# A change to a kernel

A Trainium2 kernel in raw Bass. Each change is traced through the code before it is run; then its result is given, and at the end why.

## The kernel

This version passes the check below. Parts that the changes do not touch are left out, as marked.

~~~python
from contextlib import ExitStack
import concourse.bass as bass
from concourse import mybir
from concourse.alu_op_type import AluOpType as ALU
P = 128
F32 = mybir.dt.float32
BF16 = mybir.dt.bfloat16
I32 = mybir.dt.int32
U32 = mybir.dt.uint32
ACT = mybir.ActivationFunctionType
AX_X = mybir.AxisListType.X
LN_EPS = 1e-5
def adaln_moe_kernel(nc, x, ids, w1, b1, w2, b2, gamma, beta, router_w,
                     expert_gate, expert_up, expert_down, shared_gate, shared_up, shared_down, out):
    B, S, H = x.shape
    L, _, A = w1.shape
    E, _, FF = expert_gate.shape
    K2 = FF // P
    T = B * S
    assert S == P and H == P and K2 == 2
    GROUPS = 2
    GB = B // GROUPS
    OVER = (T - P) // P
    TILES = E + OVER
    NO, RES = H, H + 1
    ROW = 2 * H + 1
    SEGMENTS = [(0, 3), (3, 6), (6, B)]
    NO_TOKEN = 4 * T
    slots = nc.dram_tensor("slots", (TILES * P, ROW), F32, kind="Internal").ap()
    out_rows = out.rearrange("b s h -> (b s) h")
    with ExitStack() as ctx:
        def sb(name, shape, dt=F32):
            return ctx.enter_context(nc.sbuf_tensor(name, shape, dt))
        def sem(name):
            return ctx.enter_context(nc.semaphore(name))
        bank = [ctx.enter_context(nc.psum_tensor(f"bank{i}", [P, 512], F32)) for i in range(8)]
        ident = sb("ident", [P, P])
        tri = sb("tri", [P, P], BF16)
        ones = sb("ones", [P, P], BF16)
        rev = sb("rev", [P, E])
        before = sb("before", [E, E], BF16)
        behind = sb("behind", [1, E], BF16)
        thresholds = sb("thresholds", [E, OVER])
        bounds = sb("bounds", [1, OVER, E - 1])
        warm = sb("warm", [P, P], BF16)
        lang_no = sb("lang_no", [P, 1])
        empty_row = sb("empty_row", [P, ROW])
        x_tok = sb("x_tok", [P, B, H])
# ... lines 49 to 52 left out
        gamma_rows = sb("gamma_rows", [L, H])
        beta_rows = sb("beta_rows", [L, H])
        rw_rows = sb("rw_rows", [E, H])
        gu_sh = sb("gu_sh", [P, 2, FF])
        down_sh = sb("down_sh", [P, K2, H])
        gu_ex = sb("gu_ex", [P, E, 2 * FF])
        down_ex = sb("down_ex", [P, E, K2, H])
        lang_hot = sb("lang_hot", [L, B])
        params = sb("params", [P, 3 * B + E])
# ... lines 62 to 77 left out
        hot = sb("hot", [P, B, E], BF16)
        over_k = sb("over_k", [E, OVER])
        over_n = sb("over_n", [E, 1], BF16)
        base = sb("base", [P, B])
# ... lines 82 to 87 left out
        slot = sb("slot", [P, B], U32)
        past = sb("past", [1, OVER, E - 1])
        over_ex_f = sb("over_ex_f", [1, OVER])
        over_ex = sb("over_ex", [1, OVER], I32)
        rows = sb("rows", [P, B, ROW])
        sg = sb("sg", [P, 2, 512])
        hs = sb("hs", [P, K2, T])
        slot_rows = sb("slot_rows", [P, TILES, ROW])
        exT = sb("exT", [P, 2, P])
        eg = sb("eg", [P, 2, FF])
        eh = sb("eh", [P, 3, FF])
        ehT = sb("ehT", [P, 2, K2, P])
        y = sb("y", [P, 4, H])
        x_in = [sem(f"x_in{i}") for i in range(2)]
        ids_in, b1_in, w1_in, w2_in, par_in = sem("ids_in"), sem("b1_in"), sem("w1_in"), sem("w2_in"), sem("par_in")
        sh_in, gu_in, down_in = sem("sh_in"), sem("gu_in"), sem("down_in")
        pool_const, dve_const = sem("pool_const"), sem("dve_const")
        lang_hot_done, params_ps, params_done = sem("lang_hot_done"), sem("params_ps"), sem("params_done")
# ... lines 106 to 111 left out
        route, hot_done, pos_ps, pos_read = sem("route"), sem("hot_done"), sem("pos_ps"), sem("pos_read")
        count_ps, over_n_done, shift_ps, warm_set = sem("count_ps"), sem("over_n_done"), sem("shift_ps"), sem("warm_set")
        slot_done, over_ex_done = sem("slot_done"), sem("over_ex_done")
        n_ps, scaled = sem("n_ps"), sem("scaled")
        fill, rows_out = sem("fill"), sem("rows_out")
        sg_ps, su_ps, sg_done, hs_done = sem("sg_ps"), sem("su_ps"), sem("sg_done"), sem("hs_done")
        sd_ps, r_done = sem("sd_ps"), sem("r_done")
        PIECES = [(0, 2), (2, 5), (5, 9), (9, TILES)]
        slot_in = [sem(f"slot_in{i}") for i in range(len(PIECES))]
        exT_ps, exT_done, gu_ps, eg_done = sem("exT_ps"), sem("exT_done"), sem("gu_ps"), sem("eg_done")
        eh_done, ehT_ps, ehT_done = sem("eh_done"), sem("ehT_ps"), sem("ehT_done")
        y_ps, y_done = sem("y_ps"), sem("y_done")
        y_out = [sem(f"y_out{i}") for i in range(4)]
        def piece_of(j):
            return next(i for i, (a, b) in enumerate(PIECES) if a <= j < b)
        EX_X, EX_GU, EX_H, EX_Y = (2, 5), (0, 1), (4, 7), (3, 6)
        SH_BANKS = [(4, 7), (0, 1)]
        def h_place(b):
            bk = bank[(2, 3, 6, 7)[2 * (b // GB) + b % 2]]
            at = (b % GB) // 2
            return bk[0:A, at * S:(at + 1) * S]
        def load_numbers(engine, row, n, high):
            values = []
            for i in range(0, n, 4):
                regs = [engine.alloc_register(f"{row.name}_{k}") for k in range(i, min(i + 4, n))]
                engine.reg_load(regs, row[0:1, i:i + len(regs)])
                values += [engine.snap(r, min_val=0, max_val=high) for r in regs]
            return values
        block = ctx.enter_context(nc.Block())
        @block.sync
        def _(sp):
            xr = x.rearrange("b s h -> s b h")
            sp.dma_start(x_tok[:, 0:GB, :], xr[:, 0:GB, :]).then_inc(x_in[0], 16)
            sp.dma_start(ids_sb[:], ids.rearrange("(a b) -> a b", a=1).to_broadcast([L, B])).then_inc(ids_in, 16)
            sp.dma_start(x_tok[:, GB:B, :], xr[:, GB:B, :]).then_inc(x_in[1], 16)
            sp.dma_start(b1_rows[:], b1).then_inc(b1_in, 16)
            sp.dma_start(w2_all[0:A, :, :], w2.rearrange("l a h -> a l h")).then_inc(w2_in, 16)
            sp.dma_start(w2_all[A:A + 1, :, :], b2.rearrange("(a l) h -> a l h", a=1)).then_inc(w2_in, 16)
            sp.dma_start(gamma_rows[:], gamma).then_inc(par_in, 16)
            sp.dma_start(beta_rows[:], beta).then_inc(par_in, 16)
            sp.dma_start(rw_rows[:], router_w).then_inc(par_in, 16)
            sp.dma_start(gu_sh[:, 0, :], shared_gate).then_inc(sh_in, 16)
            sp.dma_start(gu_sh[:, 1, :], shared_up).then_inc(sh_in, 16)
            sp.dma_start(down_sh[:], shared_down.rearrange("(k p) h -> p k h", p=P)).then_inc(sh_in, 16)
            sp.wait_ge(dve_const, 3)
            sp.dma_start(slots.rearrange("(j p) w -> p j w", p=P),
                         empty_row[:].unsqueeze(1).to_broadcast([P, TILES, ROW])).then_inc(fill, 16)
            sp.dma_start(gu_ex[:, :, 0:FF], expert_gate.rearrange("e d f -> d e f")).then_inc(gu_in, 16)
            sp.dma_start(gu_ex[:, :, FF:2 * FF], expert_up.rearrange("e d f -> d e f")).then_inc(gu_in, 16)
            sp.dma_start(down_ex[:], expert_down.rearrange("e (k p) h -> p e k h", p=P)).then_inc(down_in, 16)
            sp.wait_ge(rows_out, 16 * B)
            for i, (a, b) in enumerate(PIECES):
                sp.dma_start(slot_rows[:, a:b, :], slots[a * P:b * P, :].rearrange("(j p) w -> p j w", p=P)
                             ).then_inc(slot_in[i], 16)
        @block.gpsimd
        def _(pool):
            nc.gpsimd.memset(ident[:], 0.0).then_inc(pool_const, 1)
            pool.wait_ge(pool_const, 1)
            nc.gpsimd.affine_select(out=ident[:], in_=ident[:], compare_op=ALU.not_equal, fill=1.0, base=0,
                                    pattern=[[-1, P]], channel_multiplier=1).then_inc(pool_const, 1)
            nc.gpsimd.iota(lang_no[:], [[0, 1]], base=0, channel_multiplier=1,
                           allow_small_or_imprecise_dtypes=True).then_inc(pool_const, 1)
            pool.wait_ge(ids_in, 16)
            lang = load_numbers(nc.gpsimd, ids_sb, B, L - 1)
            pool.wait_ge(w1_in, 16)
            for b in range(0, B, 2):
                nc.gpsimd.tensor_copy(w1_sel[:, b:b + 1, :], w1_all[:, bass.ds(lang[b], 1), :]).then_inc(w1_even, 1)
            nc.gpsimd.memset(tri[:], 1.0).then_inc(pool_const, 1)
            nc.gpsimd.memset(before[:], float(P)).then_inc(pool_const, 1)
            pool.wait_ge(pool_const, 5)
            nc.gpsimd.affine_select(out=tri[:], in_=tri[:], compare_op=ALU.is_gt, fill=0.0, base=0,
                                    pattern=[[1, P]], channel_multiplier=-1).then_inc(pool_const, 1)
            nc.gpsimd.affine_select(out=before[:], in_=before[:], compare_op=ALU.is_gt, fill=0.0, base=0,
                                    pattern=[[1, E]], channel_multiplier=-1).then_inc(pool_const, 1)
            nc.gpsimd.iota(rev[:], [[-1, E]], base=E, channel_multiplier=0,
                           allow_small_or_imprecise_dtypes=True).then_inc(pool_const, 1)
            nc.gpsimd.iota(behind[:], [[-P, E]], base=P * (E - 1), channel_multiplier=0,
                           allow_small_or_imprecise_dtypes=True).then_inc(pool_const, 1)
            nc.gpsimd.iota(thresholds[:], [[P, OVER]], base=P, channel_multiplier=0,
                           allow_small_or_imprecise_dtypes=True).then_inc(pool_const, 1)
            nc.gpsimd.iota(bounds[:], [[P, OVER], [-P, E - 1]], base=P * (E - 2), channel_multiplier=0,
                           allow_small_or_imprecise_dtypes=True).then_inc(pool_const, 1)
            nc.gpsimd.iota(rows[:, :, NO].bitcast(I32), [[P, B]], base=0, channel_multiplier=1).then_inc(pool_const, 1)
            pool.wait_ge(pool_const, 12)
            pool.wait_ge(fill, 16)
            pool.wait_ge(slot_done, 1)
            for b in range(B):
                pool.wait_ge(scaled, b + 1)
                pool.wait_ge(r_done, b + 1)
                nc.gpsimd.indirect_dma_start(
                    out=slots, out_offset=bass.IndirectOffsetOnAxis(ap=slot[:, b:b + 1], axis=0),
                    in_=rows[:, b, :], in_offset=None).then_inc(rows_out, 16)
            for j in range(TILES):
                pool.wait_ge(slot_in[piece_of(j)], 16)
                pool.wait_ge(y_done, j + 1)
                nc.gpsimd.indirect_dma_start(
                    out=out_rows,
                    out_offset=bass.IndirectOffsetOnAxis(ap=slot_rows[:, j, NO:NO + 1].bitcast(U32), axis=0),
                    in_=y[:, j % 4, :], in_offset=None, bounds_check=T - 1, oob_is_err=False,
                ).then_inc(y_out[j % 4], 16)
            for i in range(4):
                pool.wait_ge(y_out[i], 16 * len(range(i, TILES, 4)))
        @block.tensor
        def _(pe):
            def keep_warm(n, blocks=4):
                for _ in range(n):
                    nc.tensor.matmul(bank[7][:, 0:blocks * P], warm[:], warm[:].unsqueeze(1).to_broadcast([P, blocks, P]),
                                     start=True, stop=True)
            pe.wait_ge(warm_set, 1)
            keep_warm(8)
            pe.wait_ge(pool_const, 2)
            for g in range(GROUPS):
                pe.wait_ge(x_in[g], 16)
# ... lines 225 to 242 left out
            for g in range(GROUPS):
# ... lines 244 to 246 left out
                for b in range(g * GB, (g + 1) * GB):
                    pe.wait_ge(hT_odd if b % 2 else hT_even, b // 2 + 1)
                    last = nc.tensor.matmul(bank[4 + g][:, (b % GB) * H:(b % GB + 1) * H], hT[:, b, :],
                                            w2_all[:, bass.ds(lang[b], 1), :], start=False, stop=(b % GB == GB - 1),
                                            skip_group_check=True)
                last.then_inc(v_ps, 1)
            pe.wait_ge(par_in, 48)
            pe.wait_ge(params_done, 1)
            nc.tensor.matmul(bank[0][:, 0:B], gamma_rows[:], lang_hot[:], start=True, stop=True)
            nc.tensor.matmul(bank[0][:, B:2 * B], beta_rows[:], lang_hot[:], start=True, stop=True)
            nc.tensor.transpose(bank[0][:, 3 * B:3 * B + E], rw_rows[:], ident[0:E, 0:E]).then_inc(params_ps, 1)
            keep_warm(8)
            pe.wait_ge(params_done, 2)
            def turn_z(b, at):
                pe.wait_ge(z_done, b + 1)
                return nc.tensor.transpose(at, z[:, b, :], ident[:])
            def router(g):
                for b in range(g * GB, (g + 1) * GB):
                    if b in (4, 5):
                        pe.wait_ge(nT_dve, b - 3)
                    else:
                        pe.wait_ge(nT_act, b + 1 if b < 4 else b - 1)
                    last = nc.tensor.matmul(bank[2][:, b * E:(b + 1) * E], nT[:, b, :], params[:, 3 * B:3 * B + E],
                                            start=True, stop=True)
                return last
            def shared_up(i, u):
                (a, b), k = SEGMENTS[i // K2], i % K2
                if i >= 2:
                    pe.wait_ge(hs_done, i - 1)
                nc.tensor.matmul(bank[SH_BANKS[k][u]][:, 0:(b - a) * S], gu_sh[:, u, k * P:(k + 1) * P],
                                 nT[:, a:b, :], start=True, stop=True).then_inc(su_ps if u else sg_ps, 1)
            def shared_down(s):
                pe.wait_ge(hs_done, K2 * (s + 1))
                pe.wait_ge(scaled, B)
                for b in range(*SEGMENTS[s]):
                    if b >= 2:
                        pe.wait_ge(r_done, b - 1)
                    for k in range(K2):
                        last = nc.tensor.matmul(bank[(3, 6)[b % 2]][:, 0:H], hs[:, k, b * S:(b + 1) * S],
                                                down_sh[:, k, :], start=(k == 0), stop=(k == K2 - 1))
                    last.then_inc(sd_ps, 1)
            for b in range(GB):
                keep_warm(1, 2)
                last = turn_z(b, bank[0][:, b * S:(b + 1) * S])
            last.then_inc(zT_ps, 1)
            for b in (4, 5):
                keep_warm(1, 2)
                last = turn_z(b, bank[1][:, (b - 4) * S:(b - 3) * S])
            last.then_inc(zT_ps, 1)
            keep_warm(2)
            pe.wait_ge(sh_in, 48)
# ... lines 298 to 305 left out
            for g in range(GROUPS):
                for b in range(g * GB, (g + 1) * GB):
                    last = nc.tensor.transpose(bank[3 + 3 * g][:, (b % GB) * H:(b % GB + 1) * H], nT[:, b, :], ident[:])
                last.then_inc(n_ps, 1)
            pe.wait_ge(pool_const, 12)
            pe.wait_ge(dve_const, 4)
            pe.wait_ge(hot_done, 1)
            for b in range(B):
                last = nc.tensor.matmul(bank[5][0:E, E:E + 1], hot[:, b, :], ones[:, 0:1], start=(b == 0), stop=(b == B - 1))
            last.then_inc(count_ps, 1)
            nc.tensor.matmul(bank[2][:, 0:B * E], tri[:], hot[:], start=True, stop=False, skip_group_check=True)
            for b in range(B - 1):
                last = nc.tensor.matmul(bank[2][:, (b + 1) * E:B * E], ones[:],
                                        hot[:, b:b + 1, :].to_broadcast([P, B - 1 - b, E]),
                                        start=False, stop=(b == B - 2), skip_group_check=True)
            last.then_inc(pos_ps, 1)
            shared_up(1, 0)
            pe.wait_ge(over_n_done, 1)
            nc.tensor.matmul(bank[5][:, 0:E], ones[0:1, :], behind[:], start=True, stop=False)
            nc.tensor.matmul(bank[5][:, 0:E], over_n[:].to_broadcast([E, P]), before[:],
                             start=False, stop=True).then_inc(shift_ps, 1)
            shared_up(1, 1)
            for s in range(len(SEGMENTS)):
                if s + 1 < len(SEGMENTS):
                    shared_up(K2 * (s + 1), 0)
                shared_down(s)
                if s + 1 < len(SEGMENTS):
                    shared_up(K2 * (s + 1), 1)
                    shared_up(K2 * (s + 1) + 1, 0)
                    shared_up(K2 * (s + 1) + 1, 1)
            def turn_x(j):
                pe.wait_ge(slot_in[piece_of(j)], 16)
                if j >= 2:
                    pe.wait_ge(exT_done, j - 1)
                nc.tensor.transpose(bank[EX_X[j % 2]][:, 0:P], slot_rows[:, j, 0:H], ident[:]).then_inc(exT_ps, 1)
            def gate_up(j):
                pe.wait_ge(exT_done, j + 1)
                if j >= 2:
                    pe.wait_ge(eh_done, j - 1)
                if j < E:
                    for i in range(2 * K2):
                        last = nc.tensor.matmul(bank[EX_GU[j % 2]][:, i * P:(i + 1) * P],
                                                gu_ex[:, j, i * P:(i + 1) * P], exT[:, j % 2, :], start=True, stop=True)
                else:
                    last = nc.tensor.matmul(bank[EX_GU[j % 2]][:], exT[:, j % 2, :], gu_ex[:, bass.ds(expert[j], 1), :],
                                            start=True, stop=True)
                last.then_inc(gu_ps, 1)
            def turn_h(j):
                o = j - E
                pe.wait_ge(eh_done, j + 1)
                if o >= 2:
                    pe.wait_ge(ehT_done, o - 1)
                for k in range(K2):
                    last = nc.tensor.transpose(bank[EX_H[j % 2]][:, k * P:(k + 1) * P], eh[:, j % 3, k * P:(k + 1) * P],
                                               ident[:])
                last.then_inc(ehT_ps, 1)
            def down(j):
                if j < E:
                    pe.wait_ge(eh_done, j + 1)
                else:
                    pe.wait_ge(ehT_done, j - E + 1)
                if j >= 2:
                    pe.wait_ge(y_done, j - 1)
                for k in range(K2):
                    hidden = eh[:, j % 3, k * P:(k + 1) * P] if j < E else ehT[:, j % 2, k, :]
                    last = nc.tensor.matmul(bank[EX_Y[j % 2]][:, 0:H], hidden, down_ex[:, bass.ds(expert[j], 1), k, :],
                                            start=(k == 0), stop=(k == K2 - 1))
                last.then_inc(y_ps, 1)
            expert = list(range(E))
            pe.wait_ge(over_ex_done, 1)
            expert += load_numbers(nc.tensor, over_ex, OVER, E - 1)
            keep_warm(26)
            turn_x(0)
            pe.wait_ge(gu_in, 32)
            pe.wait_ge(down_in, 16)
            pe.wait_ge(r_done, B)
            for j in range(TILES + 2):
                if j + 1 < TILES:
                    turn_x(j + 1)
                if j < TILES:
                    gate_up(j)
                if 2 <= j:
                    down(j - 2)
                if E <= j - 1 < TILES:
                    turn_h(j - 1)
        @block.scalar
        def _(act):
            act.dma_start(w1_all[:], w1.rearrange("l h a -> h l a")).then_inc(w1_in, 16)
            act.wait_ge(warm_set, 2)
            nc.scalar.activation(std[:, 0:1], eps[:], ACT.Sqrt)
            for g in range(GROUPS):
                act.wait_ge(xT_ps, g + 1)
                nc.scalar.activation(xT[:, g * GB:(g + 1) * GB, :], bank[g][:], ACT.Copy).then_inc(xT_done, 1)
            act.wait_ge(params_done, 1)
            for g in range(GROUPS):
                act.wait_ge(hT_ps, 2 * g + 1)
# ... lines 402 to 416 left out
            def gate_silu(i):
                n = (SEGMENTS[i // K2][1] - SEGMENTS[i // K2][0]) * S
                act.wait_ge(sg_ps, i + 1)
                if i >= 2:
                    act.wait_ge(hs_done, i - 1)
                nc.scalar.activation(sg[:, i % 2, 0:n], bank[SH_BANKS[i % K2][0]][:, 0:n], ACT.Silu).then_inc(sg_done, 1)
            def scale_rows(b):
                act.wait_ge(n_ps, b // GB + 1)
                nc.scalar.activation(rows[:, b, 0:H], bank[3 + 3 * (b // GB)][:, (b % GB) * H:(b % GB + 1) * H],
                                     ACT.Copy, scale=score[:, b:b + 1]).then_inc(scaled, 1)
            gate_silu(0)
            act.wait_ge(top_done, 1)
            nc.scalar.activation(half_tanh[:], top[:], ACT.Tanh, scale=0.5).then_inc(tanh_done, 1)
            act.wait_ge(score_done, 1)
            for b in range(GB):
                scale_rows(b)
            gate_silu(1)
            for b in range(GB, B):
                scale_rows(b)
            for i in range(2, K2 * len(SEGMENTS)):
                gate_silu(i)
            def x_evacuate(j):
                act.wait_ge(exT_ps, j + 1)
                if j >= 2:
                    act.wait_ge(gu_ps, j - 1)
                nc.scalar.activation(exT[:, j % 2, :], bank[EX_X[j % 2]][:, 0:P], ACT.Copy).then_inc(exT_done, 1)
            x_evacuate(0)
            for j in range(TILES):
                if j + 1 < TILES:
                    x_evacuate(j + 1)
                act.wait_ge(gu_ps, j + 1)
                if j >= 2:
                    act.wait_ge(eh_done, j - 1)
                nc.scalar.activation(eg[:, j % 2, :], bank[EX_GU[j % 2]][:, 0:FF], ACT.Silu).then_inc(eg_done, 1)
        @block.vector
        def _(dve):
            nc.vector.memset(warm[:], 0.0).then_inc(warm_set, 1)
# ... lines 454 to 456 left out
            dve.wait_ge(dve_const, 2)
            nc.vector.memset(empty_row[:, NO:NO + 1].bitcast(I32), NO_TOKEN).then_inc(dve_const, 1)
            nc.vector.memset(ones[:], 1.0).then_inc(dve_const, 1)
            dve.wait_ge(ids_in, 16)
            dve.wait_ge(pool_const, 3)
# ... lines 462 to 474 left out
            def statistics(g):
                dve.wait_ge(v_ps, g + 1)
                for b in range(g * GB, (g + 1) * GB):
                    nc.vector.bn_stats(stats[:, b, :], bank[4 + g][:, (b % GB) * H:(b % GB + 1) * H]
                                       ).then_inc(stats_done, 1)
                for b in range(g * GB, (g + 1) * GB):
                    dve.wait_ge(stats_done, b + 1)
                    nc.vector.bn_aggr(mv[:, b, :], stats[:, b, :]).then_inc(mv_done, 1)
            def normalize(g):
                dve.wait_ge(std_done, g + 1)
                nc.vector.reciprocal(rstd[:, g * GB:(g + 1) * GB], std[:, g * GB:(g + 1) * GB]).then_inc(rstd_done, 1)
                dve.wait_ge(rstd_done, g + 1)
                for b in range(g * GB, (g + 1) * GB):
                    nc.vector.tensor_scalar(z[:, b, :], bank[4 + g][:, (b % GB) * H:(b % GB + 1) * H],
                                            mv[:, b, 0:1], rstd[:, b:b + 1], ALU.subtract, ALU.mult).then_inc(z_done, 1)
            statistics(0)
            dve.wait_ge(params_ps, 2)
            nc.vector.tensor_copy(params[:, 0:2 * B], bank[0][:, 0:2 * B])
            nc.vector.tensor_copy(params[:, 3 * B:3 * B + E], bank[0][:, 3 * B:3 * B + E]).then_inc(params_done, 1)
            statistics(1)
            normalize(0)
            normalize(1)
            dve.wait_ge(params_done, 2)
            dve.wait_ge(zT_ps, 2)
            for b in (4, 5):
# ... lines 500 to 502 left out
            def shared_hidden(i):
                (a, b), k = SEGMENTS[i // K2], i % K2
                dve.wait_ge(sg_done, i + 1)
                dve.wait_ge(su_ps, i + 1)
                nc.vector.tensor_tensor(hs[:, k, a * S:b * S], sg[:, i % 2, 0:(b - a) * S],
                                        bank[SH_BANKS[k][1]][:, 0:(b - a) * S], ALU.mult).then_inc(hs_done, 1)
            def residual(s):
                for b in range(*SEGMENTS[s]):
                    dve.wait_ge(sd_ps, b + 1)
                    nc.vector.tensor_tensor(rows[:, b, RES:RES + H], bank[(3, 6)[b % 2]][:, 0:H], x_tok[:, b, :], ALU.add
                                            ).then_inc(r_done, 1)
            dve.wait_ge(logits_ps, 1)
            dve.wait_ge(pool_const, 12)
            logits = bank[2][:, 0:B * E].rearrange("p (b e) -> p b e", b=B)
            nc.vector.tensor_reduce(top[:], logits, AX_X, ALU.max).then_inc(top_done, 1)
# ... lines 518 to 523 left out
            dve.wait_ge(tanh_done, 1)
            nc.vector.tensor_scalar(score[:], half_tanh[:], 0.5, 0.5, ALU.mult, ALU.add).then_inc(score_done, 1)
            dve.wait_ge(route, 2)
            nc.vector.tensor_reduce(first[:], ranked[:], AX_X, ALU.max).then_inc(route, 1)
            dve.wait_ge(route, 3)
            nc.vector.tensor_tensor(hot[:], ranked[:], first[:].unsqueeze(2).to_broadcast([P, B, E]),
                                    ALU.is_equal).then_inc(hot_done, 1)
            nc.vector.tensor_scalar(base[:], first[:], -float(P), float(P * E), ALU.mult, ALU.add).then_inc(route, 1)
            shared_hidden(0)
            dve.wait_ge(count_ps, 1)
            nc.vector.tensor_scalar(over_k[:], thresholds[:], bank[5][0:E, E:E + 1], None, ALU.is_lt, ALU.add,
                                    accum_out=over_n[:]).then_inc(over_n_done, 1)
            dve.wait_ge(pos_ps, 1)
            dve.wait_ge(hot_done, 1)
            before_me = bank[2][:, 0:B * E].rearrange("p (b e) -> p b e", b=B)
            nc.vector.tensor_tensor(place_hot[:], before_me, hot[:], ALU.mult).then_inc(pos_read, 1)
            dve.wait_ge(pos_read, 1)
            nc.vector.tensor_reduce(place[:], place_hot[:], AX_X, ALU.add).then_inc(route, 1)
            dve.wait_ge(route, 5)
            nc.vector.tensor_tensor(slot_fix[:], place[:], base[:], ALU.add).then_inc(route, 1)
            dve.wait_ge(shift_ps, 1)
            nc.vector.tensor_tensor(shift_hot[:], hot[:], bank[5][:, 0:E].unsqueeze(1).to_broadcast([P, B, E]),
# ... lines 546 to 557 left out
            dve.wait_ge(route, 10)
            nc.vector.tensor_reduce(over_ex_f[:], past[:], AX_X, ALU.add).then_inc(route, 1)
            dve.wait_ge(route, 11)
            nc.vector.tensor_copy(over_ex[:], over_ex_f[:]).then_inc(over_ex_done, 1)
            for s in range(1, len(SEGMENTS)):
                for k in range(K2):
                    shared_hidden(s * K2 + k)
                residual(s)
            def gated(j):
                dve.wait_ge(eg_done, j + 1)
                if j >= 3:
                    if j - 3 < E:
                        dve.wait_ge(y_ps, j - 2)
                    else:
                        dve.wait_ge(ehT_ps, j - 3 - E + 1)
                nc.vector.tensor_tensor(eh[:, j % 3, :], eg[:, j % 2, :], bank[EX_GU[j % 2]][:, FF:2 * FF],
                                        ALU.mult).then_inc(eh_done, 1)
            def finish(j):
                dve.wait_ge(y_ps, j + 1)
                dve.wait_ge(slot_in[piece_of(j)], 16)
                if j >= 4:
                    dve.wait_ge(y_out[j % 4], 16 * (j // 4))
                nc.vector.tensor_tensor(y[:, j % 4, :], bank[EX_Y[j % 2]][:, 0:H], slot_rows[:, j, RES:RES + H],
                                        ALU.add).then_inc(y_done, 1)
            def h_evacuate(j):
                dve.wait_ge(ehT_ps, j - E + 1)
                if j - E >= 2:
                    dve.wait_ge(y_ps, j - 1)
                nc.vector.tensor_copy(ehT[:, j % 2, :, :], bank[EX_H[j % 2]][:, 0:FF]).then_inc(ehT_done, 1)
            for j in range(TILES + 2):
                if j >= 2:
                    finish(j - 2)
                if j < TILES:
                    gated(j)
                if E <= j - 1 < TILES:
                    h_evacuate(j - 1)
_INS = ["x", "itok_B_0_8", "L0_cond_W1", "L0_cond_b1", "L0_cond_W2", "L0_cond_b2", "L0_cond_gamma", "L0_cond_beta",
        "L0_ffn_router_w", "L0_ffn_expert_gate", "L0_ffn_expert_up", "L0_ffn_expert_down",
        "L0_ffn_shared_gate", "L0_ffn_shared_up", "L0_ffn_shared_down"]
def kernel(**inputs):
# ... lines 598 to 603 left out
    for name in _INS:
        a = _np.ascontiguousarray(inputs[name])
        arrays[f"in_{name}_dram"] = a
        args.append(nc.dram_tensor(f"in_{name}_dram", a.shape, _mybir.dt.from_np(a.dtype), kind="ExternalInput").ap())
    out = nc.dram_tensor("out_dram", inputs["x"].shape, _mybir.dt.float32, kind="ExternalOutput").ap()
# ... lines 609 to 612 left out
~~~

## The check

Each version is built for the chip and then run in the instruction-level simulator with its race detector on. The run must end, and the outputs must be finite and agree with the reference within bounds. A version can fail by a data race, a semaphore race, a deadlock, NaN or inf, wrong values, a read of memory that it has not written, or a refusal by the build. The simulator fills memory that was never written with NaN and refuses most reads of bytes that still belong to an earlier tile.

## Change 1, to the kernel above

~~~diff
--- before.py
+++ after.py
@@ -22,6 +22,8 @@
     GB = B // GROUPS
     OVER = (T - P) // P
     TILES = E + OVER
+    RARE = 4
+    COUNT = 2 * E
     NO, RES = H, H + 1
     ROW = 2 * H + 1
     SEGMENTS = [(0, 3), (3, 6), (6, B)]
@@ -38,8 +40,8 @@
         tri = sb("tri", [P, P], BF16)
         ones = sb("ones", [P, P], BF16)
         rev = sb("rev", [P, E])
-        before = sb("before", [E, E], BF16)
-        behind = sb("behind", [1, E], BF16)
+        before = sb("before", [E, E + 1], BF16)
+        behind = sb("behind", [1, E + 1], BF16)
         thresholds = sb("thresholds", [E, OVER])
         bounds = sb("bounds", [1, OVER, E - 1])
         warm = sb("warm", [P, P], BF16)
@@ -88,6 +90,7 @@
         slot = sb("slot", [P, B], U32)
         past = sb("past", [1, OVER, E - 1])
         over_ex_f = sb("over_ex_f", [1, OVER])
+        over_size = sb("over_size", [1, 1], I32)
         over_ex = sb("over_ex", [1, OVER], I32)
         rows = sb("rows", [P, B, ROW])
         sg = sb("sg", [P, 2, 512])
@@ -97,7 +100,7 @@
         eg = sb("eg", [P, 2, FF])
         eh = sb("eh", [P, 3, FF])
         ehT = sb("ehT", [P, 2, K2, P])
-        y = sb("y", [P, 4, H])
+        y = sb("y", [P, TILES, H])
         x_in = [sem(f"x_in{i}") for i in range(2)]
         ids_in, b1_in, w1_in, w2_in, par_in = sem("ids_in"), sem("b1_in"), sem("w1_in"), sem("w2_in"), sem("par_in")
         sh_in, gu_in, down_in = sem("sh_in"), sem("gu_in"), sem("down_in")
@@ -116,12 +119,21 @@
         fill, rows_out = sem("fill"), sem("rows_out")
         sg_ps, su_ps, sg_done, hs_done = sem("sg_ps"), sem("su_ps"), sem("sg_done"), sem("hs_done")
         sd_ps, r_done = sem("sd_ps"), sem("r_done")
-        PIECES = [(0, 2), (2, 5), (5, 9), (9, TILES)]
+        PIECES = [(E, E + 2), (E + 2, E + RARE), (0, 3), (3, E), (E + RARE, TILES)]
         slot_in = [sem(f"slot_in{i}") for i in range(len(PIECES))]
-        exT_ps, exT_done, gu_ps, eg_done = sem("exT_ps"), sem("exT_done"), sem("gu_ps"), sem("eg_done")
-        eh_done, ehT_ps, ehT_done = sem("eh_done"), sem("ehT_ps"), sem("ehT_done")
-        y_ps, y_done = sem("y_ps"), sem("y_done")
-        y_out = [sem(f"y_out{i}") for i in range(4)]
+        class Run:
+            def __init__(self, name, tiles):
+                self.tiles = tiles
+                self.n = len(tiles)
+                self.over = sum(t >= E for t in tiles)
+                for step in ("exT_ps", "exT_done", "gu_ps", "eg_done", "eh_done", "ehT_ps", "ehT_done",
+                             "y_ps", "y_done", "y_out"):
+                    self.__dict__[step] = sem(f"{name}_{step}")
+        rare = Run("rare", list(range(E + RARE, TILES)))
+        main = Run("main", list(range(E, E + RARE)) + list(range(E)))
+        def rare_in_use(engine):
+            engine.wait_ge(over_ex_done, 2)
+            return engine.value_load(over_size[0:1, 0:1], min_val=-P, max_val=P * (OVER - 1)) > P * (RARE - 1)
         def piece_of(j):
             return next(i for i, (a, b) in enumerate(PIECES) if a <= j < b)
         EX_X, EX_GU, EX_H, EX_Y = (2, 5), (0, 1), (4, 7), (3, 6)
@@ -182,10 +194,10 @@
             nc.gpsimd.affine_select(out=tri[:], in_=tri[:], compare_op=ALU.is_gt, fill=0.0, base=0,
                                     pattern=[[1, P]], channel_multiplier=-1).then_inc(pool_const, 1)
             nc.gpsimd.affine_select(out=before[:], in_=before[:], compare_op=ALU.is_gt, fill=0.0, base=0,
-                                    pattern=[[1, E]], channel_multiplier=-1).then_inc(pool_const, 1)
+                                    pattern=[[1, E + 1]], channel_multiplier=-1).then_inc(pool_const, 1)
             nc.gpsimd.iota(rev[:], [[-1, E]], base=E, channel_multiplier=0,
                            allow_small_or_imprecise_dtypes=True).then_inc(pool_const, 1)
-            nc.gpsimd.iota(behind[:], [[-P, E]], base=P * (E - 1), channel_multiplier=0,
+            nc.gpsimd.iota(behind[:], [[-P, E + 1]], base=P * (E - 1), channel_multiplier=0,
                            allow_small_or_imprecise_dtypes=True).then_inc(pool_const, 1)
             nc.gpsimd.iota(thresholds[:], [[P, OVER]], base=P, channel_multiplier=0,
                            allow_small_or_imprecise_dtypes=True).then_inc(pool_const, 1)
@@ -201,16 +213,19 @@
                 nc.gpsimd.indirect_dma_start(
                     out=slots, out_offset=bass.IndirectOffsetOnAxis(ap=slot[:, b:b + 1], axis=0),
                     in_=rows[:, b, :], in_offset=None).then_inc(rows_out, 16)
-            for j in range(TILES):
-                pool.wait_ge(slot_in[piece_of(j)], 16)
-                pool.wait_ge(y_done, j + 1)
-                nc.gpsimd.indirect_dma_start(
-                    out=out_rows,
-                    out_offset=bass.IndirectOffsetOnAxis(ap=slot_rows[:, j, NO:NO + 1].bitcast(U32), axis=0),
-                    in_=y[:, j % 4, :], in_offset=None, bounds_check=T - 1, oob_is_err=False,
-                ).then_inc(y_out[j % 4], 16)
-            for i in range(4):
-                pool.wait_ge(y_out[i], 16 * len(range(i, TILES, 4)))
+            def tiles_out(run):
+                for i, tile in enumerate(run.tiles):
+                    pool.wait_ge(slot_in[piece_of(tile)], 16)
+                    pool.wait_ge(run.y_done, i + 1)
+                    nc.gpsimd.indirect_dma_start(
+                        out=out_rows,
+                        out_offset=bass.IndirectOffsetOnAxis(ap=slot_rows[:, tile, NO:NO + 1].bitcast(U32), axis=0),
+                        in_=y[:, tile, :], in_offset=None, bounds_check=T - 1, oob_is_err=False,
+                    ).then_inc(run.y_out, 16)
+                pool.wait_ge(run.y_out, 16 * run.n)
+            with nc.gpsimd.If(rare_in_use(nc.gpsimd)):
+                tiles_out(rare)
+            tiles_out(main)
         @block.tensor
         def _(pe):
             def keep_warm(n, blocks=4):
@@ -252,11 +267,10 @@
                 last.then_inc(v_ps, 1)
             pe.wait_ge(par_in, 48)
             pe.wait_ge(params_done, 1)
-            nc.tensor.matmul(bank[0][:, 0:B], gamma_rows[:], lang_hot[:], start=True, stop=True)
-            nc.tensor.matmul(bank[0][:, B:2 * B], beta_rows[:], lang_hot[:], start=True, stop=True)
-            nc.tensor.transpose(bank[0][:, 3 * B:3 * B + E], rw_rows[:], ident[0:E, 0:E]).then_inc(params_ps, 1)
+            nc.tensor.matmul(bank[1][:, 0:B], gamma_rows[:], lang_hot[:], start=True, stop=True)
+            nc.tensor.matmul(bank[1][:, B:2 * B], beta_rows[:], lang_hot[:], start=True, stop=True)
+            nc.tensor.transpose(bank[1][:, 3 * B:3 * B + E], rw_rows[:], ident[0:E, 0:E]).then_inc(params_ps, 1)
             keep_warm(8)
-            pe.wait_ge(params_done, 2)
             def turn_z(b, at):
                 pe.wait_ge(z_done, b + 1)
                 return nc.tensor.transpose(at, z[:, b, :], ident[:])
@@ -277,18 +291,20 @@
                                  nT[:, a:b, :], start=True, stop=True).then_inc(su_ps if u else sg_ps, 1)
             def shared_down(s):
                 pe.wait_ge(hs_done, K2 * (s + 1))
-                pe.wait_ge(scaled, B)
+                pe.wait_ge(scaled, GB)
+                pe.wait_ge(pos_read, 1)
                 for b in range(*SEGMENTS[s]):
                     if b >= 2:
                         pe.wait_ge(r_done, b - 1)
                     for k in range(K2):
-                        last = nc.tensor.matmul(bank[(3, 6)[b % 2]][:, 0:H], hs[:, k, b * S:(b + 1) * S],
+                        last = nc.tensor.matmul(bank[(3, 2)[b % 2]][:, 0:H], hs[:, k, b * S:(b + 1) * S],
                                                 down_sh[:, k, :], start=(k == 0), stop=(k == K2 - 1))
                     last.then_inc(sd_ps, 1)
             for b in range(GB):
                 keep_warm(1, 2)
                 last = turn_z(b, bank[0][:, b * S:(b + 1) * S])
             last.then_inc(zT_ps, 1)
+            pe.wait_ge(params_done, 2)
             for b in (4, 5):
                 keep_warm(1, 2)
                 last = turn_z(b, bank[1][:, (b - 4) * S:(b - 3) * S])
@@ -311,7 +327,7 @@
             pe.wait_ge(dve_const, 4)
             pe.wait_ge(hot_done, 1)
             for b in range(B):
-                last = nc.tensor.matmul(bank[5][0:E, E:E + 1], hot[:, b, :], ones[:, 0:1], start=(b == 0), stop=(b == B - 1))
+                last = nc.tensor.matmul(bank[5][0:E, COUNT:COUNT + 1], hot[:, b, :], ones[:, 0:1], start=(b == 0), stop=(b == B - 1))
             last.then_inc(count_ps, 1)
             nc.tensor.matmul(bank[2][:, 0:B * E], tri[:], hot[:], start=True, stop=False, skip_group_check=True)
             for b in range(B - 1):
@@ -321,73 +337,79 @@
             last.then_inc(pos_ps, 1)
             shared_up(1, 0)
             pe.wait_ge(over_n_done, 1)
-            nc.tensor.matmul(bank[5][:, 0:E], ones[0:1, :], behind[:], start=True, stop=False)
-            nc.tensor.matmul(bank[5][:, 0:E], over_n[:].to_broadcast([E, P]), before[:],
+            nc.tensor.matmul(bank[5][:, 0:E + 1], ones[0:1, :], behind[:], start=True, stop=False)
+            nc.tensor.matmul(bank[5][:, 0:E + 1], over_n[:].to_broadcast([E, P]), before[:],
                              start=False, stop=True).then_inc(shift_ps, 1)
             shared_up(1, 1)
             for s in range(len(SEGMENTS)):
                 if s + 1 < len(SEGMENTS):
                     shared_up(K2 * (s + 1), 0)
+                    shared_up(K2 * (s + 1), 1)
                 shared_down(s)
                 if s + 1 < len(SEGMENTS):
-                    shared_up(K2 * (s + 1), 1)
                     shared_up(K2 * (s + 1) + 1, 0)
                     shared_up(K2 * (s + 1) + 1, 1)
-            def turn_x(j):
-                pe.wait_ge(slot_in[piece_of(j)], 16)
-                if j >= 2:
-                    pe.wait_ge(exT_done, j - 1)
-                nc.tensor.transpose(bank[EX_X[j % 2]][:, 0:P], slot_rows[:, j, 0:H], ident[:]).then_inc(exT_ps, 1)
-            def gate_up(j):
-                pe.wait_ge(exT_done, j + 1)
-                if j >= 2:
-                    pe.wait_ge(eh_done, j - 1)
-                if j < E:
-                    for i in range(2 * K2):
-                        last = nc.tensor.matmul(bank[EX_GU[j % 2]][:, i * P:(i + 1) * P],
-                                                gu_ex[:, j, i * P:(i + 1) * P], exT[:, j % 2, :], start=True, stop=True)
-                else:
-                    last = nc.tensor.matmul(bank[EX_GU[j % 2]][:], exT[:, j % 2, :], gu_ex[:, bass.ds(expert[j], 1), :],
-                                            start=True, stop=True)
-                last.then_inc(gu_ps, 1)
-            def turn_h(j):
-                o = j - E
-                pe.wait_ge(eh_done, j + 1)
-                if o >= 2:
-                    pe.wait_ge(ehT_done, o - 1)
-                for k in range(K2):
-                    last = nc.tensor.transpose(bank[EX_H[j % 2]][:, k * P:(k + 1) * P], eh[:, j % 3, k * P:(k + 1) * P],
-                                               ident[:])
-                last.then_inc(ehT_ps, 1)
-            def down(j):
-                if j < E:
-                    pe.wait_ge(eh_done, j + 1)
-                else:
-                    pe.wait_ge(ehT_done, j - E + 1)
-                if j >= 2:
-                    pe.wait_ge(y_done, j - 1)
-                for k in range(K2):
-                    hidden = eh[:, j % 3, k * P:(k + 1) * P] if j < E else ehT[:, j % 2, k, :]
-                    last = nc.tensor.matmul(bank[EX_Y[j % 2]][:, 0:H], hidden, down_ex[:, bass.ds(expert[j], 1), k, :],
-                                            start=(k == 0), stop=(k == K2 - 1))
-                last.then_inc(y_ps, 1)
-            expert = list(range(E))
+            def expert_tiles(run, expert):
+                def turn_x(i):
+                    pe.wait_ge(slot_in[piece_of(run.tiles[i])], 16)
+                    if i >= 2:
+                        pe.wait_ge(run.exT_done, i - 1)
+                    nc.tensor.transpose(bank[EX_X[i % 2]][:, 0:P], slot_rows[:, run.tiles[i], 0:H], ident[:]
+                                        ).then_inc(run.exT_ps, 1)
+                def gate_up(i):
+                    pe.wait_ge(run.exT_done, i + 1)
+                    if i >= 2:
+                        pe.wait_ge(run.eh_done, i - 1)
+                    if i < run.over:
+                        last = nc.tensor.matmul(bank[EX_GU[i % 2]][:], exT[:, i % 2, :],
+                                                gu_ex[:, bass.ds(expert[i], 1), :], start=True, stop=True)
+                    else:
+                        for k in range(2 * K2):
+                            last = nc.tensor.matmul(bank[EX_GU[i % 2]][:, k * P:(k + 1) * P],
+                                                    gu_ex[:, expert[i], k * P:(k + 1) * P], exT[:, i % 2, :],
+                                                    start=True, stop=True)
+                    last.then_inc(run.gu_ps, 1)
+                def turn_h(i):
+                    pe.wait_ge(run.eh_done, i + 1)
+                    if i >= 2:
+                        pe.wait_ge(run.ehT_done, i - 1)
+                    for k in range(K2):
+                        last = nc.tensor.transpose(bank[EX_H[i % 2]][:, k * P:(k + 1) * P],
+                                                   eh[:, i % 3, k * P:(k + 1) * P], ident[:])
+                    last.then_inc(run.ehT_ps, 1)
+                def down(i):
+                    if i < run.over:
+                        pe.wait_ge(run.ehT_done, i + 1)
+                    else:
+                        pe.wait_ge(run.eh_done, i + 1)
+                    if i >= 2:
+                        pe.wait_ge(run.y_done, i - 1)
+                    for k in range(K2):
+                        hidden = ehT[:, i % 2, k, :] if i < run.over else eh[:, i % 3, k * P:(k + 1) * P]
+                        last = nc.tensor.matmul(bank[EX_Y[i % 2]][:, 0:H], hidden,
+                                                down_ex[:, bass.ds(expert[i], 1), k, :],
+                                                start=(k == 0), stop=(k == K2 - 1))
+                    last.then_inc(run.y_ps, 1)
+                turn_x(0)
+                for i in range(run.n + 2):
+                    if i + 1 < run.n:
+                        turn_x(i + 1)
+                    if i < run.n:
+                        gate_up(i)
+                    if i >= 2:
+                        down(i - 2)
+                    if 1 <= i <= run.over:
+                        turn_h(i - 1)
             pe.wait_ge(over_ex_done, 1)
-            expert += load_numbers(nc.tensor, over_ex, OVER, E - 1)
-            keep_warm(26)
-            turn_x(0)
+            expert = load_numbers(nc.tensor, over_ex, OVER, E - 1)
+            pe.wait_ge(r_done, B)
             pe.wait_ge(gu_in, 32)
             pe.wait_ge(down_in, 16)
-            pe.wait_ge(r_done, B)
-            for j in range(TILES + 2):
-                if j + 1 < TILES:
-                    turn_x(j + 1)
-                if j < TILES:
-                    gate_up(j)
-                if 2 <= j:
-                    down(j - 2)
-                if E <= j - 1 < TILES:
-                    turn_h(j - 1)
+            with nc.tensor.If(rare_in_use(nc.tensor)):
+                expert_tiles(rare, expert[RARE:])
+                pe.wait_ge(rare.y_done, rare.n)
+            keep_warm(26)
+            expert_tiles(main, expert[:RARE] + list(range(E)))
         @block.scalar
         def _(act):
             act.dma_start(w1_all[:], w1.rearrange("l h a -> h l a")).then_inc(w1_in, 16)
@@ -435,19 +457,24 @@
                 scale_rows(b)
             for i in range(2, K2 * len(SEGMENTS)):
                 gate_silu(i)
-            def x_evacuate(j):
-                act.wait_ge(exT_ps, j + 1)
-                if j >= 2:
-                    act.wait_ge(gu_ps, j - 1)
-                nc.scalar.activation(exT[:, j % 2, :], bank[EX_X[j % 2]][:, 0:P], ACT.Copy).then_inc(exT_done, 1)
-            x_evacuate(0)
-            for j in range(TILES):
-                if j + 1 < TILES:
-                    x_evacuate(j + 1)
-                act.wait_ge(gu_ps, j + 1)
-                if j >= 2:
-                    act.wait_ge(eh_done, j - 1)
-                nc.scalar.activation(eg[:, j % 2, :], bank[EX_GU[j % 2]][:, 0:FF], ACT.Silu).then_inc(eg_done, 1)
+            def expert_tiles(run):
+                def x_evacuate(i):
+                    act.wait_ge(run.exT_ps, i + 1)
+                    if i >= 2:
+                        act.wait_ge(run.gu_ps, i - 1)
+                    nc.scalar.activation(exT[:, i % 2, :], bank[EX_X[i % 2]][:, 0:P], ACT.Copy).then_inc(run.exT_done, 1)
+                x_evacuate(0)
+                for i in range(run.n):
+                    if i + 1 < run.n:
+                        x_evacuate(i + 1)
+                    act.wait_ge(run.gu_ps, i + 1)
+                    if i >= 2:
+                        act.wait_ge(run.eh_done, i - 1)
+                    nc.scalar.activation(eg[:, i % 2, :], bank[EX_GU[i % 2]][:, 0:FF], ACT.Silu).then_inc(run.eg_done, 1)
+            with nc.scalar.If(rare_in_use(nc.scalar)):
+                expert_tiles(rare)
+                act.wait_ge(rare.eh_done, rare.n)
+            expert_tiles(main)
         @block.vector
         def _(dve):
             nc.vector.memset(warm[:], 0.0).then_inc(warm_set, 1)
@@ -488,11 +515,11 @@
                     nc.vector.tensor_scalar(z[:, b, :], bank[4 + g][:, (b % GB) * H:(b % GB + 1) * H],
                                             mv[:, b, 0:1], rstd[:, b:b + 1], ALU.subtract, ALU.mult).then_inc(z_done, 1)
             statistics(0)
-            dve.wait_ge(params_ps, 2)
-            nc.vector.tensor_copy(params[:, 0:2 * B], bank[0][:, 0:2 * B])
-            nc.vector.tensor_copy(params[:, 3 * B:3 * B + E], bank[0][:, 3 * B:3 * B + E]).then_inc(params_done, 1)
             statistics(1)
             normalize(0)
+            dve.wait_ge(params_ps, 2)
+            nc.vector.tensor_copy(params[:, 0:2 * B], bank[1][:, 0:2 * B])
+            nc.vector.tensor_copy(params[:, 3 * B:3 * B + E], bank[1][:, 3 * B:3 * B + E]).then_inc(params_done, 1)
             normalize(1)
             dve.wait_ge(params_done, 2)
             dve.wait_ge(zT_ps, 2)
@@ -509,7 +536,7 @@
             def residual(s):
                 for b in range(*SEGMENTS[s]):
                     dve.wait_ge(sd_ps, b + 1)
-                    nc.vector.tensor_tensor(rows[:, b, RES:RES + H], bank[(3, 6)[b % 2]][:, 0:H], x_tok[:, b, :], ALU.add
+                    nc.vector.tensor_tensor(rows[:, b, RES:RES + H], bank[(3, 2)[b % 2]][:, 0:H], x_tok[:, b, :], ALU.add
                                             ).then_inc(r_done, 1)
             dve.wait_ge(logits_ps, 1)
             dve.wait_ge(pool_const, 12)
@@ -531,7 +558,7 @@
             nc.vector.tensor_scalar(base[:], first[:], -float(P), float(P * E), ALU.mult, ALU.add).then_inc(route, 1)
             shared_hidden(0)
             dve.wait_ge(count_ps, 1)
-            nc.vector.tensor_scalar(over_k[:], thresholds[:], bank[5][0:E, E:E + 1], None, ALU.is_lt, ALU.add,
+            nc.vector.tensor_scalar(over_k[:], thresholds[:], bank[5][0:E, COUNT:COUNT + 1], None, ALU.is_lt, ALU.add,
                                     accum_out=over_n[:]).then_inc(over_n_done, 1)
             dve.wait_ge(pos_ps, 1)
             dve.wait_ge(hot_done, 1)
@@ -559,38 +586,39 @@
             nc.vector.tensor_reduce(over_ex_f[:], past[:], AX_X, ALU.add).then_inc(route, 1)
             dve.wait_ge(route, 11)
             nc.vector.tensor_copy(over_ex[:], over_ex_f[:]).then_inc(over_ex_done, 1)
+            nc.vector.tensor_copy(over_size[:], bank[5][0:1, E:E + 1]).then_inc(over_ex_done, 1)
             for s in range(1, len(SEGMENTS)):
                 for k in range(K2):
                     shared_hidden(s * K2 + k)
                 residual(s)
-            def gated(j):
-                dve.wait_ge(eg_done, j + 1)
-                if j >= 3:
-                    if j - 3 < E:
-                        dve.wait_ge(y_ps, j - 2)
-                    else:
-                        dve.wait_ge(ehT_ps, j - 3 - E + 1)
-                nc.vector.tensor_tensor(eh[:, j % 3, :], eg[:, j % 2, :], bank[EX_GU[j % 2]][:, FF:2 * FF],
-                                        ALU.mult).then_inc(eh_done, 1)
-            def finish(j):
-                dve.wait_ge(y_ps, j + 1)
-                dve.wait_ge(slot_in[piece_of(j)], 16)
-                if j >= 4:
-                    dve.wait_ge(y_out[j % 4], 16 * (j // 4))
-                nc.vector.tensor_tensor(y[:, j % 4, :], bank[EX_Y[j % 2]][:, 0:H], slot_rows[:, j, RES:RES + H],
-                                        ALU.add).then_inc(y_done, 1)
-            def h_evacuate(j):
-                dve.wait_ge(ehT_ps, j - E + 1)
-                if j - E >= 2:
-                    dve.wait_ge(y_ps, j - 1)
-                nc.vector.tensor_copy(ehT[:, j % 2, :, :], bank[EX_H[j % 2]][:, 0:FF]).then_inc(ehT_done, 1)
-            for j in range(TILES + 2):
-                if j >= 2:
-                    finish(j - 2)
-                if j < TILES:
-                    gated(j)
-                if E <= j - 1 < TILES:
-                    h_evacuate(j - 1)
+            def expert_tiles(run):
+                def gated(i):
+                    dve.wait_ge(run.eg_done, i + 1)
+                    if i >= 3:
+                        dve.wait_ge(run.ehT_ps if i - 3 < run.over else run.y_ps, i - 2)
+                    nc.vector.tensor_tensor(eh[:, i % 3, :], eg[:, i % 2, :], bank[EX_GU[i % 2]][:, FF:2 * FF],
+                                            ALU.mult).then_inc(run.eh_done, 1)
+                def finish(i):
+                    tile = run.tiles[i]
+                    dve.wait_ge(run.y_ps, i + 1)
+                    dve.wait_ge(slot_in[piece_of(tile)], 16)
+                    nc.vector.tensor_tensor(y[:, tile, :], bank[EX_Y[i % 2]][:, 0:H], slot_rows[:, tile, RES:RES + H],
+                                            ALU.add).then_inc(run.y_done, 1)
+                def h_evacuate(i):
+                    dve.wait_ge(run.ehT_ps, i + 1)
+                    if i >= 2:
+                        dve.wait_ge(run.y_ps, i - 1)
+                    nc.vector.tensor_copy(ehT[:, i % 2, :, :], bank[EX_H[i % 2]][:, 0:FF]).then_inc(run.ehT_done, 1)
+                for i in range(run.n + 2):
+                    if i >= 2:
+                        finish(i - 2)
+                    if i < run.n:
+                        gated(i)
+                    if 1 <= i <= run.over:
+                        h_evacuate(i - 1)
+            with nc.vector.If(rare_in_use(nc.vector)):
+                expert_tiles(rare)
+            expert_tiles(main)
 _INS = ["x", "itok_B_0_8", "L0_cond_W1", "L0_cond_b1", "L0_cond_W2", "L0_cond_b2", "L0_cond_gamma", "L0_cond_beta",
         "L0_ffn_router_w", "L0_ffn_expert_gate", "L0_ffn_expert_up", "L0_ffn_expert_down",
         "L0_ffn_shared_gate", "L0_ffn_shared_up", "L0_ffn_shared_down"]
~~~

### Trace

1. Hunks in order.
- `RARE = 4`, `COUNT = 2 * E`; `before`, `behind` widen to E+1 columns; new `over_size`; `y` gets TILES slots.
- New `PIECES`; ten semaphores per `Run`; `rare_in_use` waits `over_ex_done` 2 and loads `over_size`.
- Pool: wider `affine_select` and `iota`; `tiles_out` per run, the rare one under `If`.
- PE: gamma, beta and router transpose move from bank[0] to bank[1]; `wait_ge(params_done, 2)` moves behind the group-0 `turn_z`.
- `shared_down`: waits `scaled` GB and `pos_read` 1; banks (3, 2); `shared_up` order changes.
- Count moves to column COUNT of bank[5]; shift widens to 0:E+1.
- PE, ACT, DVE tile loops become per-run functions.
- DVE: params copies move behind `normalize(0)` and read bank[1]; `residual` reads (3, 2); new copy into `over_size`.

2. Numbers. `bank[g][:]` is copied into GB·128 columns of `xT`, so GB = 4, B = 8, T = 1024, OVER = 7. E is not printed. Rare has 3 tiles, all overflow; main has 4 overflow tiles plus E. The pieces cover tiles 0..E+6 once each.

3. The `params` copy. The printed copies write `params[:, 0:2 * B]` and `params[:, 3 * B:3 * B + E]` from bank[1]. The printed PE lines increment `params_ps` once, while DVE waits for 2. So one more increment comes from elsewhere. The PE waits `params_done` 1 before overwriting the bank, ACT waits `params_done` 1 before the hT stage, and columns 2B:3B have no printed writer. This fits an earlier matmul and copy for the bias, in lines that are left out (partly left out: kernel); their bank is not printed. The new printed reads of bank[1] cover exactly the columns that the three new PE writes fill.

4. Is bank[1] free when gamma lands there? Its printed earlier reader is the ACT copy `bank[g][:]` into `xT`, g = 1, incrementing `xT_done`. Before the gamma matmul the PE passes `pe.wait_ge(hT_odd ..., b // 2 + 1)` up to b = 7. For b = 6 that is `hT_even` 4. The hT of group 1 depends on `xT` of group 1, so the ACT copy is complete by data dependence. The exact waits are in the left-out lines. No printed line leaves the read open.

5. Bank[0] without the `params_done` 2 wait. `turn_z(0)` writes bank[0] after `z_done` 1. In the new DVE order nothing printed reads bank[0] for params any more. `z_done` follows `v_ps`, which follows the `xT` group-0 read by data dependence. The PE also passed `params_done` 1. Bank[1] is rewritten by `turn_z(4)` only after `params_done` 2, which sits on the second copy. The first copy carries no increment. The Trainium skill, PSUM page, states that the VectorE queue is strict FIFO; `turn_z(4)` also waits `z_done` 5, from a later DVE instruction. This pair had the same shape before.

6. Deadlock in the reorder? DVE runs `statistics(1)` and `normalize(0)`, then waits `params_ps` 2. The PE issues those matmuls after `v_ps` 2, `par_in` 48 and `params_done` 1, none of which need the later copy. `normalize(0)` needs `std_done` 1 from ACT, whose printed wait on `params_done` is only for 1. The unseen ACT nT stage may wait for `params_done` 2; the group-0 `zT_ps` comes without it, and DVE reaches the copy unaided. No cycle shows.

7. `shared_down` into banks 3 and 2. Bank[3] is read by `scale_rows(0..3)`; `scaled` 4 closes it. Bank[6] is no longer written here. Bank[2] is last read by the `place_hot` product, closed by `pos_read` 1. Reuse: b = 2 waits `r_done` 1, b = 7 waits 6. Later `down(1)` writes bank[6]: PE passed `slot_in`, which follows `rows_out` 128, which follows `scaled` 8 on Pool. That chain closes bank[6].

8. `shared_up` order. s = 0: `shared_up(2,0)` and `(2,1)` wait `hs_done` 1; `shared_down(0)` waits 2; i = 3 waits 2. s = 1: i = 4 waits `hs_done` 3, which needs i = 2 and, before it on DVE, `residual(0)`, fed by `shared_down(0)`, which the PE has already issued. `su_ps` and `sg_ps` still count in i order. `keep_warm(26)` writes bank[7] after `r_done` 8, which follows the last `shared_hidden`.

9. The new `over_size` copy. It reads `bank[5][0:1, E:E + 1]`, written by the shift matmuls; DVE waited `shift_ps` 1. `behind[E]` = 128(E−1) − 128E = −128. Column E of `before` is 128 on every row, since E − p > 0. The value is 128(N−1) for N overflow tiles. N ≤ 7 gives −128..768, inside the declared bounds. The test `> 384` means N ≥ 5, exactly when tile E+4 is used. The count at column 2E is outside 0:E+1, and the shift matmul waits `over_n_done`.

10. Is that read ordered before the next PE write of bank[5]? `turn_x(1)` writes `bank[EX_X[1]]` = bank[5]. The PE runs `rare_in_use`, waiting `over_ex_done` 2, first. Both copies have then completed.

11. Can `over_ex_done` 1 be met by different increments? PE waits for 1 and then loads `over_ex`. Two DVE copies now increment it with no wait between. Both come from one engine queue, strict FIFO per step 5, like `z_done` or `stats_done`. The first increment belongs to the `over_ex` copy. No second engine increments it.

12. Main loop by hand, over = 4. PE i = 1: `gate_up(1)`, `turn_h(0)` waits `eh_done` 1. i = 2: `down(0)` waits `ehT_done` 1, given by DVE `h_evacuate(0)` at its i = 1. DVE i = 3: `finish(1)`, then `gated(3)` waits `ehT_ps` 1, freeing `eh` slot 0; `h_evacuate(2)` waits `y_ps` 1, freeing `ehT` slot 0. i = 4: `turn_h(3)` waits `ehT_done` 2. i = 6: `down(4)` waits `eh_done` 5 and `y_done` 3; `gated(6)` waits `ehT_ps` 4. `gated(7)` waits `y_ps` 5, the reader of `eh` slot 1. Last trip: `down(n−1)` waits `y_done` n−2. `y` is written once per tile, so the removed `y_out` wait has nothing to guard. Expert lists match tile order.

13. Rare to main. PE waits `rare.y_done` 3, which follows every rare PSUM read. ACT waits `rare.eh_done` 3, covering `eg` and, through `gu_ps`, `exT`. DVE `finish(2)` waited `rare.y_ps` 3, covering `eh` and `ehT`. All four engines load one value, so they branch alike.

14. Rare skipped. SP still loads piece 4, and no engine then waits on `slot_in[4]`. Nothing reads those rows. How the end of the block treats an unwaited DMA, the Trainium skill does not say. The semaphore count grows by about a dozen; `y` grows by a few KiB.

15. Weighing. No printed line gives a fault. Open risks, ranked: the unseen early use of banks 0 and 1, the builder's handling of `value_load` with `If`, and the unwaited piece 4. The riskiest new printed access is the `over_size` read of bank[5], closed by `engine.wait_ge(over_ex_done, 2)` before `turn_x(1)`. The forecast is a pass.

Verdict before the run: it passes the check (chance of passing: 66 in 100).

### Result

The version failed with a semaphore race.

~~~text
SemaphoreRace: The program ends on core 0 but no engine of the core is ordered after these semaphore increments. Wait for each on core 0 before the program ends (a plain Pool drain also waits for Pool's own DMAs):
  semaphore $159 slot_in4: SP (I-74) (incremented it to 16)
~~~

## Trying a fix

Step 14 found this: slot_in4 is the semaphore of piece (E + RARE, TILES), which SP (I-74) loads unconditionally, while every wait on it stands in a rare branch. A repair supplies one unconditional wait; SP's stream end delays no tile work. The other four pieces are waited in main.

~~~diff
--- before.py
+++ after.py
@@ -176,4 +176,5 @@
                 sp.dma_start(slot_rows[:, a:b, :], slots[a * P:b * P, :].rearrange("(j p) w -> p j w", p=P)
                              ).then_inc(slot_in[i], 16)
+            sp.wait_ge(slot_in[len(PIECES) - 1], 16)
         @block.gpsimd
         def _(pool):
~~~

SP now waits for 16 on the last semaphore of slot_in, whichever way the branch goes, so the final increment is ordered before the program ends. The wait follows all five loads and depends only on the last one, so it adds no cycle. The waits in the rare branch keep their counts. The remaining risk is a second fault, such as wrong values, that the first report hid; the trace gives no sign of one. Chance of passing: 90 in 100.

The patched version passed the check.

The run confirms that the one added wait on SP closes the fault and that no second one stood behind it in this check; it was not run on a chip. On the taken branch Pool, PE and DVE all wait on `slot_in[4]`, so the report implies that the checked input skipped the branch, and the pass says nothing of the code inside it. The patch cures: SP really ends after the load, on both paths. It takes back no part of the change. By the same rule an unconditional wait on Pool, outside its `If`, would also do.

## Why change 1 failed

The deciding rule comes from the message: some engine must be ordered after each DMA's increment before the program ends, whether or not anything reads the data. In the kernel before the change, the loops over `range(TILES)` waited for all four pieces unconditionally. Waits on the other pieces do not cover the last one: SP issues it after them, on a semaphore of its own.

Nothing reads those rows on the skipped path. Whether a DMA left unwaited at the program's end does harm on a chip was not run.

The trace in hindsight. Step 14 reached the place: "SP still loads piece 4, and no engine then waits on `slot_in[4]`. Nothing reads those rows." It left open what the end of the block does with such a DMA, and step 15 ranked it last of three open risks and forecast a pass. The unchecked assumption was that an increment with no reader needs no waiter. The printed code hinted otherwise: the passing kernel waited for every `slot_in` piece unconditionally and ended Pool on the `y_out` waits, though nothing in the kernel reads the output. Step 15's "No printed line gives a fault" was therefore false: the unconditional SP loop and the waits under `If` are both printed.

Step 14 also miscounts: 21 semaphores are added (20 in the two runs, one `slot_in`) and 13 removed, a net 8, not "about a dozen". The reordering that step 5 weighed and the double increment of step 11 remain in the patched version, so the check finds no fault in either.

To carry over. When a change moves the consumers of a DMA under an `If`, check the skipped path: if the `dma_start(...).then_inc(...)` is still issued unconditionally, some engine must be ordered after its full count on that path too before the program ends, for example by a wait outside the branch, even where nothing reads the data.
